# A change to a kernel

A Trainium2 kernel in raw Bass. Each change is traced through the code before it is run; then its result is given, and at the end why.

## The inputs

From the reference program:

~~~python
kernel_name = 'mk_seq_postln_d1_jaxref_r4_2d740a'
_drawn_inputs = setup_inputs
def setup_inputs(seed: int=0):
    np.random.seed(seed)
    _w = jnp.asarray
    def _L0_attn_setup():
        import jax, jax.numpy as jnp
        import numpy as np
        B, T, C = (2, 512, 512)
        NH, NKV, HD = (16, 8, 64)
        SOFTCAP = 50.0
        ROPE_BASE = 10000.0
        def _rotate_half(x):
            x1, x2 = (x[..., :x.shape[-1] // 2], x[..., x.shape[-1] // 2:])
            return jnp.concatenate((-x2, x1), axis=-1)
        def _rope_cos_sin(t, head_dim, dtype):
            inv_freq = 1.0 / ROPE_BASE ** (jnp.arange(0, head_dim, 2, dtype=jnp.int32).astype(jnp.float32) / head_dim)
            pos = jnp.arange(t, dtype=jnp.float32)
            freqs = pos[:, None] * inv_freq[None, :]
            emb = jnp.concatenate((freqs, freqs), axis=-1)
            return (jnp.cos(emb).astype(dtype)[None, None], jnp.sin(emb).astype(dtype)[None, None])
        key = jax.random.key(seed)
        ks = jax.random.split(key, 5)
        s = 0.02
        return {'X': jax.random.normal(ks[0], (B, T, C), dtype=jnp.float32), 'Wq': jax.random.normal(ks[1], (C, NH * HD), dtype=jnp.float32) * s, 'Wk': jax.random.normal(ks[2], (C, NKV * HD), dtype=jnp.float32) * s, 'Wv': jax.random.normal(ks[3], (C, NKV * HD), dtype=jnp.float32) * s, 'Wo': jax.random.normal(ks[4], (NH * HD, C), dtype=jnp.float32) * s}
    _L0_attn_in = _L0_attn_setup()
    def _L0_ffn_setup():
        import jax, jax.numpy as jnp
        import numpy as np
        EPS = 1e-07
        def per_token_quant_int8(x, eps=EPS):
            absmax = jnp.max(jnp.abs(x), axis=-1, keepdims=True)
            scale = jnp.maximum(absmax, eps) / 127.0
            q = jnp.clip(jnp.round(x / scale), -128, 127).astype(jnp.int8)
            return (q, scale)
        key = jax.random.key(seed)
        k1, k2, k3, k4 = jax.random.split(key, 4)
        B, S, IN, OUT = (4, 1024, 512, 512)
        x = jax.random.normal(k1, (B, S, IN), dtype=jnp.float32)
        weight = jax.random.randint(k2, (OUT, IN), -127, 128, dtype=jnp.int32).astype(jnp.int8)
        w_scale = jax.random.uniform(k3, (OUT, 1), dtype=jnp.float32) * 0.01 + 0.0001
        bias = jax.random.normal(k4, (OUT,), dtype=jnp.float32)
        return {'x': x, 'weight': weight, 'w_scale': w_scale, 'bias': bias}
    _L0_ffn_in = _L0_ffn_setup()
    _d = {'L0_attn_X': _L0_attn_in['X'], 'L0_attn_Wq': _L0_attn_in['Wq'], 'L0_attn_Wk': _L0_attn_in['Wk'], 'L0_attn_Wv': _L0_attn_in['Wv'], 'L0_attn_Wo': _L0_attn_in['Wo'], 'L0_ffn_weight': _L0_ffn_in['weight'], 'L0_ffn_w_scale': _L0_ffn_in['w_scale'], 'L0_ffn_bias': _L0_ffn_in['bias']}
    _x0 = _d['L0_attn_X']
    _d['L0_attn_X'] = jax.random.normal(jax.random.fold_in(jax.random.key(seed), 1), (4, 1024, 512), dtype=_x0.dtype)
    del _x0
    return _d
def setup_inputs(seed=0):
    import zlib
    import numpy as np
    out = dict(_drawn_inputs(seed))
    spreads = {}
    factors = {'L0_attn_Wq': 8.0, 'L0_attn_Wk': 8.0}
    for name, (base, spread) in spreads.items():
        noise = np.random.default_rng([zlib.crc32(name.encode()), seed]).standard_normal(out[name].shape)
        drawn = base * np.exp(spread * noise) if base else spread * noise
        out[name] = jnp.asarray(drawn.astype(out[name].dtype))
    for name, factor in factors.items():
        out[name] = (out[name] * factor).astype(out[name].dtype)
    return out
~~~

## The kernel

This version passes the check below. Parts that the changes do not touch are left out, as marked.

~~~python
from contextlib import ExitStack
import numpy as np
import concourse.bass as bass
from concourse import mybir
ALU = mybir.AluOpType
ACT = mybir.ActivationFunctionType
F32 = mybir.dt.float32
F32R = mybir.dt.float32r
BF16 = mybir.dt.bfloat16
F16 = mybir.dt.float16
I8 = mybir.dt.int8
I32 = mybir.dt.int32
AX_X = mybir.AxisListType.X
P = 128
NH, NKV, HD = 16, 8, 64
SOFTCAP = 50.0
SCORE_SCALE = 256.0 ** -0.5
ROPE_BASE = 10000.0
QUANT_EPS, LN_EPS = 1e-7, 1e-5
ROUND = 12582912.0
# ... lines 21 to 31 stand in the diff
    rope_sin: bass.AP,
    out: bass.AP,
):
    B, T, C = X.shape
    NT = T // P
    KC = C // P
    REP = NH // NKV
    KO = NH * HD // P
    QKV = (REP + 2) * HD
    NQK = REP + 1
    VW = HD + 1
    QT = NT // 2
    assert (T, C, REP, HD, KC) == (1024, 512, 2, 64, 4)
    SCORE_TILES = [[(0, 0)], [(0, 1), (0, 7)], [(0, 2), (0, 6)], [(0, 3), (0, 5)], [(0, 4), (1, 4)],
                   [(1, 0)], [(1, 1), (1, 7)], [(1, 2), (1, 6)], [(1, 3), (1, 5)]]
    NS = len(SCORE_TILES)
# ... lines 48 to 53 stand in the diff
        for head, kt in SCORE_TILES[s]:
            n = T - kt * P
            found.append((head, kt, col, n))
            col += n
# ... lines 58 to 81 stand in the diff
        sin = sb("sin", [P, NT, HD])
        ident = sb("ident", [P, P])
        ident16 = sb("ident16", [P, P], BF16)
        w_scale = sb("w_scale", [P, C])
        bias = sb("bias", [P, C])
        rot = sb("rot", [P, 2, NQK * HD])
        rot_sin = sb("rot_sin", [P, NQK * HD])
        x_in = sb("x_in", [P, XRING, C])
        z = sb("z", [P, 2, C])
        q16 = sb("q16", [P, C], BF16)
        q16T = sb("q16T", [P, KC, P], BF16)
        f16 = sb("f16", [P, C], F16)
        recip = sb("recip", [P, 2, QT, 1])
        stats = sb("stats", [P, 2, 6])
        mv = sb("mv", [P, 2, 2])
        veps = sb("veps", [P, 2])
        rstd = sb("rstd", [P, 2])
        shift = sb("shift", [P, 2])
        minus_half = sb("minus_half", [P, 1])
        eps = sb("eps", [P, 1])
        amax = sb("amax", [P, 2])
        in_scale = sb("in_scale", [P, 4])
        inv_scale = sb("inv_scale", [P, 1])
        blocks = probs[:, :, :].rearrange("p a (h c) -> p (a h) c", h=2)
        x1 = blocks[:, 0:2, :]
        ffn = blocks[:, 2:2 + FRING, :]
        q_big = blocks[:, 5, :]
        ps = ctx.enter_context(nc.psum_tensor("ps", [P, 8, 512], F32))
        S_BANK, PV_BANK, PROJ_BANK, TR_BANK = 0, 4, 6, 7
        scores = ps[:, 0:4, :].rearrange("p (a h) c -> p a (h c)", a=2)
        pv = ps[:, PV_BANK:PV_BANK + 2, 0:QT * VW].rearrange("p a (q e) -> p a q e", e=VW)
# ... lines 113 to 119 stand in the diff
        wo_raw = sem("wo_raw")
# ... lines 121 to 138 stand in the diff
        rot_mul = sem("rot_mul")
        proj_read = sem("proj_read")
        rotated = sem("rotated")
# ... lines 142 to 144 left out
        scored = sem("scored")
        capped = sem("capped")
# ... lines 147 to 153 left out
        yT_lo = sem("yT_lo")
        o_done = sem("o_done")
        x1_done = sem("x1_done")
# ... lines 157 to 180 left out
        def rows_upto(b, t):
            return b * NT + (t + 1)
        def x1_upto(b, t):
            return rows_upto(b, t) + 1
# ... lines 185 to 189 left out
        def pairs_upto(b, j, t):
            return b * (NKV * NT) + (j * NT + t + 1)
        def splits_upto(b, j, t):
            return b * (NKV * NT // 2) + (j * NT + t + 1) // 2
        def scores_upto(b, g):
            return b * (NKV * NS) + (g + 1)
        def pv_upto(b, g, head=1):
            j, s = divmod(g, NS)
            n = s + 1 + (s > MIXED or (s == MIXED and head == 1))
# ... lines 199 to 208 stand in the diff
            return (j + 2, 0) if k == NS - 1 and j + 2 < NKV else None
        def turn_in(j, k):
            return (j + 1, k - 1) if j + 1 < NKV and k >= 2 and k % 2 == 0 else None
        def pv_in(j, k):
            if k < 2:
# ... lines 214 to 271 stand in the diff
                         Wo.rearrange("(k p) n -> p k n", p=P)).then_inc(wo_raw, 16)
            sp.wait_ge(wo_hi_done, 1)
            sp.dma_start(wo_scratch[:, 0:KO * C], flat_y[:, KO * C:2 * KO * C]).then_inc(wo_stored, 16)
# ... lines 275 to 320 stand in the diff
                mm.then_inc(qk_turned, 1)
            def score(b, j, s):
                g = j * NS + s
                if s == 0:
                    pe.wait_ge(qk_ready, splits_upto(b, j, NT - 1))
                if g >= 2:
                    pe.wait_ge(capped, scores_upto(b, g - 2))
                for head, kt, col, n in strips(s):
                    keys = slice(kt * P, (kt + 1) * P)
                    done = 0
                    while done < n:
# ... lines 332 to 334 left out
                        for part in (0, 1):
                            mm = nc.tensor.matmul(scores[:, g % 2, c:c + w], qkT[:, j % 2, 2 + part, keys],
                                                  qkT[:, j % 2, head, q0:q0 + w], start=(part == 0), stop=(part == 1))
                        done += w
                mm.then_inc(scored, 1)
            def weigh(b, j, s, only):
                g = j * NS + s
                pe.wait_ge(masked, scores_upto(b, g))
# ... lines 343 to 347 left out
                if s == 0:
                    pe.wait_ge(proj_read, pairs_upto(b, j, NT - 1))
                for head, kt, col, n in strips(s):
                    if only is not None and head != only:
                        continue
                    for q in range(kt, NT):
                        c = col + (q - kt) * P
                        bank = q // QT
# ... lines 356 to 359 left out
                        mm = nc.tensor.matmul(pv[:, bank, q % QT, :], probs[:, g % PRING, c:c + P],
                                              v[:, j % 2, kt, :], start=start, stop=True, skip_group_check=True)
                mm.then_inc(pv_done, 1)
            def turn_y(b, t):
                if t == 0:
                    pe.wait_ge(head_out, heads_upto(b, NKV - 1, 1))
                if t >= 2:
                    pe.wait_ge(yT_lo, rows_upto(b, t - 2))
                for k in range(KO):
                    mm = nc.tensor.transpose(scores[:, t % 2, k * P:(k + 1) * P],
# ... lines 370 to 384 stand in the diff
                pe.wait_ge(q_done, rows_upto(b, t))
                for k in range(KC):
                    mm = nc.tensor.transpose(q16_ps[:, k * P:(k + 1) * P], q16[:, k * P:(k + 1) * P], ident16[:, :])
# ... lines 388 to 405 stand in the diff
                for j in range(NKV):
                    for k in range(NS):
                        before, behind = pv_in(j, k)
                        for at in before:
                            weigh(b, *at)
                        if at := turn_in(j, k):
                            turn_qk(b, *at)
                        score(b, j, k)
                        if at := proj_in(j, k):
                            project(b, *at)
                        for at in behind:
                            weigh(b, *at)
                weigh(b, NKV - 1, NS - 2, None)
                weigh(b, NKV - 1, NS - 1, None)
            def row_phase(b):
                turn_y(b, 0)
                for t in range(NT):
                    if t + 1 < NT:
                        turn_y(b, t + 1)
                    if t >= 2:
                        turn_q(b, t - 2)
                    project_out(b, t, 0)
# ... lines 428 to 438 stand in the diff
                next_rows_steps(first_pair, tail, b + 1, b)
            attention(B - 1)
            row_phase(B - 1)
            next_rows_steps(first_pair, tail, None, B - 1)
        @block.scalar
        def _(act):
            for k in range(KC):
                act.wait_ge(w_loaded[k], 48)
                for raw, c0, c1 in ((raw_q, 0, REP * HD), (raw_k, REP * HD, NQK * HD), (raw_v, NQK * HD, QKV)):
                    cp = nc.scalar.activation(w_split[:, 0, k, :, c0:c1],
# ... lines 449 to 465 stand in the diff
                for n, dst, src, part in ((0, 0, 0, 0), (1, 0, HD, 0), (2, 0, 0, 1), (2, HD, 0, 1)):
                    cp = nc.scalar.activation(
                        qkT[dst:dst + HD, j % 2, n, rows].rearrange("p (i c) -> p i c", i=2),
                        turned_qk[src:src + HD, :, part, :], ACT.Copy)
                cp.then_inc(qk_hi, 1)
            def cap(b, g):
                act.wait_ge(scored, scores_upto(b, g))
                if g >= PRING:
                    act.wait_ge(pv_done, pv_upto(b, g - PRING))
                nc.scalar.activation(probs[:, g % PRING, :], scores[:, g % 2, :], ACT.Tanh,
                                     scale=SCORE_SCALE / SOFTCAP).then_inc(capped, 1)
            def exponent(b, g):
                act.wait_ge(capped, scores_upto(b, g))
                nc.scalar.activation(probs[:, g % PRING, :], probs[:, g % PRING, :], ACT.Exp,
# ... lines 480 to 486 stand in the diff
                act.wait_ge(shift1, rows_upto(b, t))
                if t >= 2:
                    act.wait_ge(x2_done, rows_upto(b, t - 2))
                nc.scalar.activation(z[:, t % 2, :], x1[:, t % 2, :], ACT.Identity, bias=shift[:, 0:1],
                                     scale=rstd[:, 0:1]).then_inc(z_done, 1)
            def norm2(b, t):
# ... lines 493 to 495 left out
            def store(b, t):
                act.wait_ge(normed, rows_upto(b, t))
                act.dma_start(out_rows[b, t], ffn[:, t % FRING, :]).then_inc(out_stored[t % FRING], 16)
            def keep_q(b, t):
# ... lines 500 to 510 stand in the diff
                    for k in range(NS):
                        g = j * NS + k
# ... lines 513 to 518 stand in the diff
            def row_phase(b):
                split_y(b, 0)
                for t in range(NT):
                    if t + 1 < NT:
                        split_y(b, t + 1)
                    if t >= 4:
                        store(b, t - 4)
                    if t >= 2:
                        keep_q(b, t - 2)
                    if t >= 1:
# ... lines 529 to 554 stand in the diff
                    sub = nc.vector.tensor_tensor(
# ... lines 556 to 578 stand in the diff
                cos_t = cos[:, t, :].unsqueeze(1).unsqueeze(1).broadcast_to([P, NQK, 2, HD // 2])
                sin_t = sin[:, t, :].rearrange("p (s d) -> p s d", s=2).unsqueeze(1).broadcast_to(
                    [P, NQK, 2, HD // 2])
                turned = rot[:, t % 2, :].rearrange("p (h s d) -> p h s d", h=NQK, s=2)
                if (j, t) != (0, 0):
                    dve.wait_ge(rotated, pairs_upto(b, j, t - 1))
                nc.vector.tensor_tensor(rot_sin[:, :].rearrange("p (h s d) -> p h s d", h=NQK, s=2), swapped,
                                        sin_t, ALU.mult)
# ... lines 587 to 593 stand in the diff
            def split_qk(b, j, t):
                dve.wait_ge(qk_hi, splits_upto(b, j, t))
                rows = slice((t - 1) * P, (t + 1) * P)
                for n, hi, dst, src, part in ((0, 0, HD, 0, 0), (1, 1, HD, HD, 0), (3, 2, 0, 0, 1), (3, 2, HD, 0, 1)):
                    sub = nc.vector.tensor_tensor(
                        qkT[dst:dst + HD, j % 2, n, rows].rearrange("p (i c) -> p i c", i=2),
                        turned_qk[src:src + HD, :, part, :],
                        qkT[0:HD, j % 2, hi, rows].rearrange("p (i c) -> p i c", i=2).bitcast(F32), ALU.subtract)
                sub.then_inc(qk_ready, 1)
            def finish_head(b, j, head):
                dve.wait_ge(pv_done, pv_upto(b, j * NS + (MIXED if head == 0 else NS - 1), head))
                if (j, head) != (0, 0):
                    dve.wait_ge(head_out, heads_upto(b, j, head - 1))
                nc.vector.reciprocal(recip[:, :, :, :], pv[:, :, :, HD:VW]).then_inc(recip_done, 1)
                dve.wait_ge(recip_done, heads_upto(b, j, head))
                h = j * REP + head
                nc.vector.tensor_tensor(
                    y[:, :, h * HD:(h + 1) * HD].rearrange("p (a q) d -> p a q d", a=2), pv[:, :, :, 0:HD],
# ... lines 612 to 626 stand in the diff
                    dve.wait_ge(shift1, rows_upto(b, t - 1))
                nc.vector.bn_stats(stats[:, 0, :], x1[:, t % 2, :]).then_inc(stat1, 1)
                dve.wait_ge(stat1, rows_upto(b, t))
# ... lines 630 to 635 left out
            def quantise(b, t):
# ... lines 637 to 654 left out
                nc.vector.tensor_scalar(q16[:, :], q_big, ROUND, None, ALU.subtract).then_inc(q_done, 1)
            def rescale(b, t):
# ... lines 657 to 662 left out
            def stats2(b, t):
# ... lines 664 to 666 left out
                nc.vector.bn_stats(stats[:, 1, :], ffn[:, t % FRING, :]).then_inc(stat2, 1)
                dve.wait_ge(stat2, rows_upto(b, t))
                dve.sem_inc(wait_passed, 1)
# ... lines 670 to 684 stand in the diff
                            finish_head(b, j, 0)
                        if at := turn_in(j, k):
# ... lines 687 to 692 stand in the diff
            def row_phase(b):
                split_y(b, 0)
                for t in range(NT):
# ... lines 696 to 699 left out
                    if t >= 1:
                        quantise(b, t - 1)
                    if t >= 3:
                        stats2(b, t - 3)
                    if t >= 2:
                        rescale(b, t - 2)
# ... lines 706 to 720 stand in the diff
        def _(pool):
            nc.gpsimd.memset(minus_half[:, :], -0.5).then_inc(const_zero, 1)
            nc.gpsimd.memset(eps[:, :], LN_EPS).then_inc(const_zero, 1)
            nc.gpsimd.memset(ident[:, :], 0.0).then_inc(const_zero, 1)
            nc.gpsimd.memset(ident16[:, :], 0.0).then_inc(const_zero, 1)
            pool.wait_ge(const_zero, 4)
            for i in (ident, ident16):
                nc.gpsimd.affine_select(out=i[:, :], in_=i[:, :], compare_op=ALU.not_equal, fill=1.0, base=0,
                                        pattern=[[-1, P]], channel_multiplier=1).then_inc(const_made, 1)
            def mask(b, g):
                pool.wait_ge(exped, scores_upto(b, g))
                pool.sem_inc(wait_passed, 1)
                found = strips(g % NS)
                view = probs[:, g % PRING, 0:P]
                step = found[1][2] if len(found) > 1 else P
                diag = bass.AP(tensor=view.tensor, offset=view.offset,
                               ap=[[PRING * T, P], [step, len(found)], [1, P]])
                nc.gpsimd.affine_select(out=diag, in_=diag, compare_op=ALU.is_ge, fill=0.0, base=0,
# ... lines 739 to 748 left out
            def residual2(b, t):
                pool.wait_ge(scaled, 1 + rows_upto(b, t))
                if t >= 1:
                    pool.wait_ge(x2_done, rows_upto(b, t - 1))
                nc.gpsimd.tensor_tensor(f16[:, :], ffn[:, t % FRING, :], bias[:, :], ALU.add).then_inc(biased, 1)
# ... lines 754 to 761 stand in the diff
                for t in range(NT + 3):
                    if 0 <= t - 1 < NT:
                        inverse_std(b, t - 1, 0, mv1, veps1, rstd1, z_done)
# ... lines 765 to 768 left out
_INS = ["L0_attn_X", "L0_attn_Wq", "L0_attn_Wk", "L0_attn_Wv", "L0_attn_Wo", "L0_ffn_weight",
        "L0_ffn_w_scale", "L0_ffn_bias"]
def rope_tables(T):
    inv_freq = (1.0 / np.float32(ROPE_BASE) ** (np.arange(0, HD, 2, dtype=np.float32) / np.float32(HD))
                ).astype(np.float32)
    angle = (np.arange(T, dtype=np.float32)[:, None] * inv_freq[None, :]).astype(np.float32)
    sine = np.sin(angle).astype(np.float32)
    return np.cos(angle).astype(np.float32), np.concatenate([-sine, sine], axis=1)
def kernel(**inputs):
    import concourse.bacc as bacc
# ... lines 779 to 786 stand in the diff
    result = nc.dram_tensor("result", (B, T, C), F32, kind="ExternalOutput").ap()
    attention_block(nc, *args, result)
    r = run_bass_kernel_spmd(nc, [arrays], core_ids=[0])
    return r.results[0]["result"]
~~~

## The check

Each version is built for the chip and then run in the instruction-level simulator with its race detector on. The run must end, and the outputs must be finite and agree with the reference within bounds. A version can fail by a data race, a semaphore race, a deadlock, NaN or inf, wrong values, a read of memory that it has not written, or a refusal by the build. The simulator fills memory that was never written with NaN and refuses most reads of bytes that still belong to an earlier tile.

## Change 1, to the kernel above

~~~diff
--- before.py
+++ after.py
@@ -21,11 +21,12 @@
 def attention_block(
     nc: bass.Bass,
     X: bass.AP,
+    X_T: bass.AP,
     Wq: bass.AP,
     Wk: bass.AP,
     Wv: bass.AP,
     Wo: bass.AP,
-    ffn_weight: bass.AP,
+    ffn_weight_T: bass.AP,
     ffn_w_scale: bass.AP,
     ffn_bias: bass.AP,
     rope_cos: bass.AP,
@@ -48,6 +49,8 @@
     MIXED = 4
     PRING = 3
     XRING = 3
+    XU = 4
+    XW = T // XU
     FRING = 3
     def strips(s):
         col, found = 0, []
@@ -58,24 +61,30 @@
         return found
     wo_scratch = nc.dram_tensor("wo_split", [P, 2 * KO * C], F32, kind="Internal").ap()
     x_rows = X.rearrange("b (t p) c -> b t p c", p=P)
+    x_cols = X_T.rearrange("b (k p) (u c) -> b u p k c", p=P, c=XW)
     out_rows = out.rearrange("b (t p) c -> b t p c", p=P)
     with ExitStack() as ctx:
+        place = {}
         def sb(name, shape, dt=F32):
+            place[name] = nc.sbuf_base
             return ctx.enter_context(nc.sbuf_tensor(name, shape, dt))
+        def over(name, base, shape, dt, skip=0):
+            return nc.alloc_sbuf_tensor_at(name, shape, dt, offset=place[base] + skip)
         def sem(name):
             return ctx.enter_context(nc.semaphore(name))
         w_split = sb("w_split", [P, 2, KC, NKV, QKV], F32R)
-        xw = sb("xw", [P, 2 * KC * T], F32R)
-        xT = xw[:, :].rearrange("p (s k t) -> p s k t", s=2, k=KC)
-        wo = xw[:, :].rearrange("p (s k n) -> p s k n", s=2, k=KO)
+        xT = sb("xT", [P, 2, KC, T], F32R)
+        x_raw = over("x_raw", "xT", [P, KC, T], F32, skip=4 * KC * T)
         y = sb("y", [P, NT, NH * HD])
         qkT = sb("qkT", [P, 2, 4, T], F32R)
-        yT = qkT[:, :, :, :].rearrange("p a b t -> p a (b t)").rearrange(
-            "p a (s k n) -> p a s k n", a=2, s=2, n=P)[:, :, :, 0:KO, :]
+        wo = over("wo", "qkT", [P, 2, KO, C], F32R)
         flat_y = y[:, :, :].rearrange("p a c -> p (a c)")
         raw_q, raw_k, raw_v = (flat_y[:, c0 * KC * HD:(c0 + n) * KC * HD].rearrange("p (k c) -> p k c", k=KC)
                                for c0, n in ((0, NH), (NH, NKV), (NH + NKV, NKV)))
         v = sb("v", [P, 2, NT, VW])
+        even_y_hi = sb("even_y_hi", [P, KO, P], F32R)
+        odd_y_hi = over("odd_y_hi", "v", [P, KO, P], F32R)
+        y_lows = over("y_lows", "y", [P, NT, KO, P], F32R)
         probs = sb("probs", [P, PRING, T])
         ffn_wT = sb("ffn_wT", [P, KC, C], BF16)
         cos = sb("cos", [P, NT, HD // 2])
@@ -113,7 +122,6 @@
         turned_qk = ps[:, TR_BANK, :].rearrange("p (i n c) -> p i n c", i=2, n=2)
         q16_ps = ps[:, PV_BANK, 0:C // 2].bitcast(BF16)
         ffn_ps = ps[:, PV_BANK + 1, :]
-        ffn_turn_ps = ps[:, PV_BANK:PV_BANK + 2, :].bitcast(BF16).rearrange("p a (h c) -> p (a h) c", h=2)
         w_loaded = [sem(f"w_loaded{k}") for k in range(KC)]
         w_hi_done = sem("w_hi_done")
         w_lo_done = sem("w_lo_done")
@@ -121,18 +129,18 @@
         wo_hi_done = sem("wo_hi_done")
         wo_lo_done = sem("wo_lo_done")
         wo_stored = sem("wo_stored")
-        wo_loaded = sem("wo_loaded")
+        wo_hi_loaded = sem("wo_hi_loaded")
+        wo_lo_loaded = sem("wo_lo_loaded")
+        ones_set = sem("ones_set")
         ffn_loaded = sem("ffn_loaded")
         ffn_cast = sem("ffn_cast")
-        ffn_turned = sem("ffn_turned")
-        ffn_ready = sem("ffn_ready")
         const_loaded = sem("const_loaded")
         scales_loaded = sem("scales_loaded")
         const_zero = sem("const_zero")
         const_made = sem("const_made")
+        xT_loaded = [sem(f"xT_loaded{u}") for u in range(XU)]
         x_loaded = [sem(f"x_loaded{s}") for s in range(XRING)]
         out_stored = [sem(f"out_stored{s}") for s in range(FRING)]
-        xT_turned = sem("xT_turned")
         xT_hi = sem("xT_hi")
         xT_lo = sem("xT_lo")
         projected = sem("projected")
@@ -199,10 +207,17 @@
             return b * (NKV * (NS + 1)) + (j * (NS + 1) + n)
         def heads_upto(b, j, head):
             return b * NH + (j * REP + head + 1)
-        def x_arrived(eng, b, phase, t):
-            s = x_slot(phase, t)
-            per_seq = sum(x_slot(ph, i) == s for ph in (0, 1) for i in range(NT))
-            eng.wait_ge(x_loaded[s], b * (16 * per_seq) + 16 * x_loads(phase, t))
+        def x_arrived(eng, b, t):
+            s = t % XRING
+            eng.wait_ge(x_loaded[s], b * (16 * len(range(s, NT, XRING))) + 16 * (t // XRING + 1))
+        def parts_upto(b, u):
+            return b * XU + (u + 1)
+        def proj_bank(j, t):
+            return t % 4 if j == 0 else PROJ_BANK
+        def y_hi(t):
+            return odd_y_hi[:, :, :] if t % 2 else even_y_hi[:, :, :]
+        def y_lo(t):
+            return y_lows[:, t, :, :]
         def proj_in(j, k):
             if k < NT - 1:
                 return (j + 1, k + 1) if j + 1 < NKV else None
@@ -214,58 +229,57 @@
                 return [], [(j - 1, NS - 2 + k, None)] if j > 0 else []
             s = k - 2
             return ([(j, s, 0)], [(j, s, 1)]) if s == MIXED else ([], [(j, s, None)])
+        def split_in(j, k):
+            return k - 2 if j == NKV - 1 and 0 <= k - 2 < XU else None
         def next_rows_steps(work, tail, b, after):
-            for u in range(NT + 3):
+            for u in range(NT + 2):
                 if b is not None:
                     work(b, u)
                 if after is not None:
                     for step, t in tail.get(u, []):
                         step(after, t)
-        def x_slot(phase, t):
-            return (t + 2 * (1 - phase)) % XRING
-        def x_loads(phase, t):
-            s = x_slot(phase, t)
-            before = sum(x_slot(0, i) == s for i in range(NT if phase else t + 1))
-            return before + (sum(x_slot(1, i) == s for i in range(t + 1)) if phase else 0)
         block = ctx.enter_context(nc.Block())
         @block.sync
         def _(sp):
-            def load_x(b, phase, t):
-                sp.dma_start(x_in[:, x_slot(phase, t), :], x_rows[b, t]).then_inc(x_loaded[x_slot(phase, t)], 16)
-            def load_turned(b, first=0):
-                for t in range(first, NT):
-                    if t >= XRING:
-                        sp.wait_ge(xT_turned, rows_upto(b, t - XRING))
-                    else:
-                        sp.wait_ge(x1_done, x1_upto(b - 1, NT - XRING + t))
-                    load_x(b, 0, t)
-            def load_residual(b):
+            def load_x(b, t):
+                sp.dma_start(x_in[:, t % XRING, :], x_rows[b, t]).then_inc(x_loaded[t % XRING], 16)
+            def load_x_turned(b, u):
+                sp.dma_start(x_raw[:, :, u * XW:(u + 1) * XW], x_cols[b, u]
+                             ).then_inc(xT_loaded[u], 16)
+            def loads(b, more):
+                for t in range(XRING):
+                    sp.wait_ge(x1_done, x1_upto(b - 1, NT - 1))
+                    load_x(b, t)
+                if more:
+                    sp.wait_ge(projected, pairs_upto(b, NKV - 1, NT - 1))
+                    for u in range(XU):
+                        load_x_turned(b + 1, u)
                 sp.wait_ge(wo_stored, 32)
-                sp.wait_ge(projected, pairs_upto(b, NKV - 1, NT - 1))
-                sp.dma_start(xw[:, :].bitcast(F32), wo_scratch).then_inc(wo_loaded, 16)
-                for t in range(NT):
-                    if t >= XRING:
-                        sp.wait_ge(x1_done, x1_upto(b, t - XRING))
-                    else:
-                        sp.wait_ge(xT_turned, rows_upto(b, NT - 1))
-                    load_x(b, 1, t)
+                sp.wait_ge(scored, scores_upto(b, (NKV - 1) * NS - 1))
+                sp.dma_start(wo[:, 0, :, :].rearrange("p k n -> p (k n)").bitcast(F32),
+                             wo_scratch[:, 0:KO * C]).then_inc(wo_hi_loaded, 16)
+                sp.wait_ge(scored, scores_upto(b, NKV * NS - 1))
+                sp.dma_start(wo[:, 1, :, :].rearrange("p k n -> p (k n)").bitcast(F32),
+                             wo_scratch[:, KO * C:2 * KO * C]).then_inc(wo_lo_loaded, 16)
+                for t in range(XRING, NT):
+                    sp.wait_ge(x1_done, x1_upto(b, t - XRING))
+                    load_x(b, t)
             sp.sem_inc(x1_done, 1)
             sp.sem_inc(scaled, 1)
-            load_x(0, 0, 0)
+            load_x_turned(0, 0)
             for k in range(KC):
                 rows = slice(k * P, (k + 1) * P)
                 for raw, src in ((raw_q, Wq), (raw_k, Wk), (raw_v, Wv)):
                     sp.dma_start(raw[:, k, :], src[rows, :]).then_inc(w_loaded[k], 16)
-                if 1 + k < XRING:
-                    load_x(0, 0, 1 + k)
+            for u in range(1, XU):
+                load_x_turned(0, u)
             sp.dma_start(cos[:, :, :], rope_cos.rearrange("(t p) c -> p t c", p=P)).then_inc(const_loaded, 16)
             sp.dma_start(sin[:, :, :], rope_sin.rearrange("(t p) c -> p t c", p=P)).then_inc(const_loaded, 16)
             sp.dma_start(probs[:, 0, :].bitcast(I32)[:, 0:KC * C // 4].rearrange("p (k c) -> p k c", k=KC),
-                         ffn_weight.rearrange("(k p) c -> p k c", p=P)).then_inc(ffn_loaded, 16)
+                         ffn_weight_T.rearrange("(k p) c -> p k c", p=P)).then_inc(ffn_loaded, 16)
             sp.dma_start(w_scale[:, :], ffn_w_scale.rearrange("n a -> (a n)").partition_broadcast(P)
                          ).then_inc(scales_loaded, 16)
             sp.dma_start(bias[:, :], ffn_bias.partition_broadcast(P)).then_inc(scales_loaded, 16)
-            load_turned(0, XRING)
             sp.wait_ge(w_hi_done, KC)
             sp.wait_ge(w_lo_done, KC)
             sp.dma_start(flat_y[:, 0:KO * C].rearrange("p (k n) -> p k n", k=KO),
@@ -275,46 +289,35 @@
             sp.wait_ge(wo_lo_done, 1)
             sp.dma_start(wo_scratch[:, KO * C:2 * KO * C], flat_y[:, 0:KO * C]).then_inc(wo_stored, 16)
             with sp.Fori(0, B - 1) as b:
-                load_residual(b)
-                load_turned(b + 1)
-            load_residual(B - 1)
+                loads(b, True)
+            loads(B - 1, False)
         @block.tensor
         def _(pe):
-            def turn_ffn_weight():
-                pe.wait_ge(ffn_cast, 1)
-                w16 = probs[:, 1, :].bitcast(BF16).rearrange("p (k c) -> p k c", k=KC)
-                for ki in range(KC):
-                    for ko in range(KC):
-                        mm = nc.tensor.transpose(ffn_turn_ps[:, ki, ko * P:(ko + 1) * P],
-                                                 w16[:, ko, ki * P:(ki + 1) * P], ident16[:, :])
-                mm.then_inc(ffn_turned, 1)
-            def turn_x(b, t):
-                x_arrived(pe, b, 0, t)
-                if t >= 4:
-                    pe.wait_ge(xT_lo, rows_upto(b, t - 4))
-                for k in range(KC):
-                    mm = nc.tensor.transpose(ps[:, t % 4, k * P:(k + 1) * P],
-                                             x_in[:, x_slot(0, t), k * P:(k + 1) * P], ident[:, :])
-                mm.then_inc(xT_turned, 1)
             def project(b, j, t):
                 if j == 0:
-                    pe.wait_ge(xT_lo, rows_upto(b, t))
+                    pe.wait_ge(xT_lo, parts_upto(b, t * P // XW))
                     if t == 0:
-                        pe.wait_ge(x1_done, x1_upto(b - 1, NT - 1))
                         if isinstance(b, int) and b == 0:
                             pe.wait_ge(w_lo_done, KC)
-                if (j, t) != (0, 0):
+                        else:
+                            pe.wait_ge(yT_lo, rows_upto(b - 1, NT - 1))
+                    if t >= 4:
+                        pe.wait_ge(proj_read, pairs_upto(b, 0, t - 4))
+                else:
                     pe.wait_ge(proj_read, pairs_upto(b, j, t - 1))
                 rows = slice(t * P, (t + 1) * P)
                 for k in range(KC):
                     for a, w in ((0, 0), (0, 1), (1, 0)):
-                        mm = nc.tensor.matmul(ps[:, PROJ_BANK, 0:QKV], xT[:, a, k, rows], w_split[:, w, k, j, :],
+                        mm = nc.tensor.matmul(ps[:, proj_bank(j, t), 0:QKV], xT[:, a, k, rows],
+                                              w_split[:, w, k, j, :],
                                               start=(k == 0 and a == w == 0), stop=(k == KC - 1 and a == 1))
                 mm.then_inc(projected, 1)
             def turn_qk(b, j, t):
                 pe.wait_ge(rotated, pairs_upto(b, j, t))
                 if (j, t) != (0, 1):
                     pe.wait_ge(qk_ready, splits_upto(b, j, t - 2))
+                else:
+                    pe.wait_ge(x1_done, x1_upto(b - 1, NT - 1))
                 for i in range(2):
                     nc.tensor.transpose(turned_qk[:, i, 0, :], rot[:, i, 0:REP * HD], ident[:, :])
                     mm = nc.tensor.transpose(turned_qk[0:HD, i, 1, :], rot[:, i, REP * HD:NQK * HD], ident[:, :])
@@ -370,15 +373,19 @@
                                              y[:, t, k * P:(k + 1) * P], ident[:, :])
                 mm.then_inc(yT_turned, 1)
             def project_out(b, t, half):
-                pe.wait_ge(yT_lo, rows_upto(b, t))
+                bank = ps[:, PROJ_BANK + t % 2, :]
+                products = [(k, a, w) for k in range(KO) for a, w in ((0, 0), (0, 1), (1, 0))]
                 if t == 0:
-                    pe.wait_ge(wo_loaded, b * 16 + 16)
-                if t >= 2:
-                    pe.wait_ge(x1_done, x1_upto(b, t - 2))
-                for k in range(half * KO // 2, (half + 1) * KO // 2):
-                    for a, w in ((0, 0), (0, 1), (1, 0)):
-                        mm = nc.tensor.matmul(ps[:, PROJ_BANK + t % 2, :], yT[:, t % 2, a, k, :], wo[:, w, k, :],
-                                              start=(k == 0 and a == w == 0), stop=(k == KO - 1 and a == 1))
+                    products.sort(key=lambda p: p[2])
+                    pe.wait_ge(wo_lo_loaded if half else wo_hi_loaded, b * 16 + 16)
+                cut = (2 * KO if t == 0 else 3 * KO // 2)
+                if half == 0:
+                    pe.wait_ge(yT_lo, rows_upto(b, t))
+                    if t >= 2:
+                        pe.wait_ge(x1_done, x1_upto(b, t - 2))
+                for n, (k, a, w) in list(enumerate(products))[cut if half else 0:None if half else cut]:
+                    mm = nc.tensor.matmul(bank, (y_lo(t) if a else y_hi(t))[:, k, :], wo[:, w, k, :],
+                                          start=(n == 0), stop=(n == 3 * KO - 1))
                 if half:
                     mm.then_inc(o_done, 1)
             def turn_q(b, t):
@@ -388,18 +395,18 @@
                 mm.then_inc(q_turned, 1)
             def linear(b, t):
                 pe.wait_ge(qT_ready, rows_upto(b, t))
+                if t == 0:
+                    pe.wait_ge(ffn_cast, 1)
                 if t >= 1:
                     pe.wait_ge(scaled, 1 + rows_upto(b, t - 1))
                 for k in range(KC):
                     mm = nc.tensor.matmul(ffn_ps, q16T[:, k, :], ffn_wT[:, k, :], start=(k == 0), stop=(k == KC - 1))
                 mm.then_inc(acc_done, 1)
             def first_pair(b, u):
+                if u >= 3 and u % 2 == 1:
+                    turn_qk(b, 0, u - 2)
                 if u < NT:
-                    turn_x(b, u)
-                if u >= 4 and u % 2 == 0:
-                    turn_qk(b, 0, u - 3)
-                if 1 <= u <= NT:
-                    project(b, 0, u - 1)
+                    project(b, 0, u)
                 if u == NT + 1:
                     project(b, 1, 0)
             def attention(b):
@@ -428,11 +435,9 @@
                     if t >= 2:
                         linear(b, t - 2)
                     project_out(b, t, 1)
-            tail = {1: [(turn_q, NT - 2)], 3: [(linear, NT - 2)], 5: [(turn_q, NT - 1)], 7: [(linear, NT - 1)]}
-            pe.wait_ge(const_made, 4)
+            tail = {0: [(turn_q, NT - 2)], 2: [(linear, NT - 2)], 5: [(turn_q, NT - 1)], 7: [(linear, NT - 1)]}
+            pe.wait_ge(const_made, 2)
             next_rows_steps(first_pair, tail, 0, None)
-            turn_ffn_weight()
-            pe.wait_ge(ffn_ready, 1)
             with pe.Fori(0, B - 1) as b:
                 attention(b)
                 row_phase(b)
@@ -449,17 +454,14 @@
                                               raw[:, k, :].rearrange("p (j c) -> p j c", j=NKV), ACT.Copy)
                 cp.then_inc(w_hi_done, 1)
             def prepare_late():
-                act.wait_ge(ffn_turned, 1)
-                nc.scalar.activation(ffn_wT[:, :, :], ffn_turn_ps, ACT.Copy).then_inc(ffn_ready, 1)
                 act.wait_ge(wo_raw, 16)
                 act.wait_ge(w_lo_done, KC)
                 nc.scalar.activation(flat_y[:, KO * C:2 * KO * C].bitcast(F32R), flat_y[:, 0:KO * C],
                                      ACT.Copy).then_inc(wo_hi_done, 1)
-            def split_x(b, t):
-                act.wait_ge(xT_turned, rows_upto(b, t))
-                nc.scalar.activation(xT[:, 0, :, t * P:(t + 1) * P],
-                                     ps[:, t % 4, :].rearrange("p (k n) -> p k n", k=KC),
-                                     ACT.Copy).then_inc(xT_hi, 1)
+            def split_x(b, u):
+                act.wait_ge(xT_loaded[u], b * 16 + 16)
+                cols = slice(u * XW, (u + 1) * XW)
+                nc.scalar.activation(xT[:, 0, :, cols], x_raw[:, :, cols], ACT.Copy).then_inc(xT_hi, 1)
             def round_qk(b, j, t):
                 act.wait_ge(qk_turned, splits_upto(b, j, t))
                 rows = slice((t - 1) * P, (t + 1) * P)
@@ -480,7 +482,7 @@
                                      scale=SOFTCAP).then_inc(exped, 1)
             def split_y(b, t):
                 act.wait_ge(yT_turned, rows_upto(b, t))
-                nc.scalar.activation(yT[:, t % 2, 0, :, :],
+                nc.scalar.activation(y_hi(t),
                                      scores[:, t % 2, :].rearrange("p (k n) -> p k n", k=KO),
                                      ACT.Copy).then_inc(yT_hi, 1)
             def norm1(b, t):
@@ -500,11 +502,9 @@
                 act.wait_ge(q_turned, rows_upto(b, t))
                 nc.scalar.activation(q16T[:, :, :].rearrange("p k n -> p (k n)"), q16_ps, ACT.Copy).then_inc(qT_ready, 1)
             def first_pair(b, u):
-                if u < NT:
-                    split_x(b, u)
-                if u >= 4 and u % 2 == 0:
-                    round_qk(b, 0, u - 3)
-            def attention(b):
+                if u >= 3 and u % 2 == 1:
+                    round_qk(b, 0, u - 2)
+            def attention(b, more):
                 for s in range(FRING):
                     act.wait_ge(out_stored[s], stores_upto(b, s - FRING))
                 for j in range(NKV):
@@ -513,6 +513,8 @@
                         if at := turn_in(j, k):
                             round_qk(b, *at)
                         cap(b, g)
+                        if more and (u := split_in(j, k)) is not None:
+                            split_x(b + 1, u)
                         if g >= 1:
                             exponent(b, g - 1)
                 exponent(b, NKV * NS - 1)
@@ -529,26 +531,26 @@
                         norm1(b, t - 1)
                     if t >= 3:
                         norm2(b, t - 3)
-            tail = {0: [(store, NT - 4)], 1: [(keep_q, NT - 2)], 2: [(norm1, NT - 1), (norm2, NT - 3)],
-                    4: [(store, NT - 3)], 5: [(keep_q, NT - 1)], 6: [(norm2, NT - 2)], 8: [(store, NT - 2)],
-                    NT + 2: [(norm2, NT - 1), (store, NT - 1)]}
+            tail = {0: [(store, NT - 4), (keep_q, NT - 2)], 1: [(norm1, NT - 1), (norm2, NT - 3)],
+                    3: [(store, NT - 3)], 5: [(keep_q, NT - 1), (norm2, NT - 2)], 7: [(store, NT - 2)],
+                    NT + 1: [(norm2, NT - 1), (store, NT - 1)]}
             for s in range(FRING):
                 act.sem_inc(out_stored[s], 16)
+            for u in range(XU):
+                split_x(0, u)
             next_rows_steps(first_pair, tail, 0, None)
             prepare_late()
             with act.Fori(0, B - 1) as b:
-                attention(b)
+                attention(b, True)
                 row_phase(b)
                 next_rows_steps(first_pair, tail, b + 1, b)
-            attention(B - 1)
+            attention(B - 1, False)
             row_phase(B - 1)
             next_rows_steps(first_pair, tail, None, B - 1)
             for s in range(FRING):
                 act.wait_ge(out_stored[s], stores_upto(B, s - FRING))
         @block.vector
         def _(dve):
-            for par in range(2):
-                nc.vector.memset(v[:, par, :, HD:VW], 1.0).then_inc(const_made, 1)
             for k in range(KC):
                 dve.wait_ge(w_hi_done, k + 1)
                 for raw, c0, c1 in ((raw_q, 0, REP * HD), (raw_k, REP * HD, NQK * HD), (raw_v, NQK * HD, QKV)):
@@ -556,23 +558,26 @@
                         w_split[:, 1, k, :, c0:c1], raw[:, k, :].rearrange("p (j c) -> p j c", j=NKV),
                         w_split[:, 0, k, :, c0:c1].bitcast(F32), ALU.subtract)
                 sub.then_inc(w_lo_done, 1)
-            dve.wait_ge(const_loaded, 32)
             def prepare_late():
                 dve.wait_ge(wo_hi_done, 1)
                 nc.vector.tensor_tensor(flat_y[:, 0:KO * C].bitcast(F32R), flat_y[:, 0:KO * C],
                                         flat_y[:, KO * C:2 * KO * C], ALU.subtract).then_inc(wo_lo_done, 1)
                 dve.wait_ge(scales_loaded, 32)
                 dve.wait_ge(wo_stored, 32)
-            def split_x(b, t):
-                dve.wait_ge(xT_hi, rows_upto(b, t))
-                x_hi = xT[:, 0, :, t * P:(t + 1) * P].bitcast(F32)
-                nc.vector.tensor_tensor(xT[:, 1, :, t * P:(t + 1) * P],
-                                        ps[:, t % 4, :].rearrange("p (k n) -> p k n", k=KC), x_hi,
-                                        ALU.subtract).then_inc(xT_lo, 1)
+            def split_x(b, u):
+                dve.wait_ge(xT_hi, parts_upto(b, u))
+                cols = slice(u * XW, (u + 1) * XW)
+                nc.vector.tensor_tensor(xT[:, 1, :, cols], x_raw[:, :, cols],
+                                        xT[:, 0, :, cols].bitcast(F32), ALU.subtract).then_inc(xT_lo, 1)
+            def set_ones(b):
+                if not (isinstance(b, int) and b == 0):
+                    dve.wait_ge(o_done, rows_upto(b - 1, NT - 1))
+                nc.vector.memset(v[:, :, :, HD:VW], 1.0).then_inc(ones_set, 1)
             def rope(b, j, t):
                 n = j * NT + t
                 dve.wait_ge(projected, pairs_upto(b, j, t))
-                whole = ps[:, PROJ_BANK, 0:NQK * HD]
+                bank = ps[:, proj_bank(j, t), :]
+                whole = bank[:, 0:NQK * HD]
                 halves = whole.rearrange("p (h s d) -> p h s d", h=NQK, s=2)
                 swapped = bass.AP(tensor=whole.tensor, offset=whole.offset + HD // 2,
                                   ap=[[8 * 512, P], [HD, NQK], [-(HD // 2), 2], [1, HD // 2]])
@@ -587,7 +592,7 @@
                 if n >= 2:
                     dve.wait_ge(qk_turned, splits_upto(b, 0, n - 2 + (t + 1) % 2))
                 nc.vector.tensor_tensor(turned, halves, cos_t, ALU.mult).then_inc(rot_mul, 1)
-                nc.vector.tensor_copy(v[:, j % 2, t, 0:HD], ps[:, PROJ_BANK, NQK * HD:QKV]).then_inc(proj_read, 1)
+                nc.vector.tensor_copy(v[:, j % 2, t, 0:HD], bank[:, NQK * HD:QKV]).then_inc(proj_read, 1)
                 dve.wait_ge(rot_mul, pairs_upto(b, j, t))
                 nc.vector.tensor_tensor(rot[:, t % 2, :], rot[:, t % 2, :], rot_sin[:, :],
                                         ALU.add).then_inc(rotated, 1)
@@ -612,15 +617,14 @@
                     recip[:, :, :, :].broadcast_to([P, 2, QT, HD]), ALU.mult).then_inc(head_out, 1)
             def split_y(b, t):
                 dve.wait_ge(yT_hi, rows_upto(b, t))
-                nc.vector.tensor_tensor(yT[:, t % 2, 1, :, :],
-                                        scores[:, t % 2, :].rearrange("p (k n) -> p k n", k=KO),
-                                        yT[:, t % 2, 0, :, :].bitcast(F32), ALU.subtract).then_inc(yT_lo, 1)
+                nc.vector.tensor_tensor(y_lo(t), scores[:, t % 2, :].rearrange("p (k n) -> p k n", k=KO),
+                                        y_hi(t).bitcast(F32), ALU.subtract).then_inc(yT_lo, 1)
             def residual1(b, t):
                 dve.wait_ge(o_done, rows_upto(b, t))
-                x_arrived(dve, b, 1, t)
+                x_arrived(dve, b, t)
                 if t >= 2:
                     dve.wait_ge(z_done, rows_upto(b, t - 2))
-                nc.vector.tensor_tensor(x1[:, t % 2, :], ps[:, PROJ_BANK + t % 2, :], x_in[:, x_slot(1, t), :],
+                nc.vector.tensor_tensor(x1[:, t % 2, :], ps[:, PROJ_BANK + t % 2, :], x_in[:, t % XRING, :],
                                         ALU.add).then_inc(x1_done, 1)
                 dve.wait_ge(x1_done, x1_upto(b, t))
                 if t >= 1:
@@ -670,15 +674,15 @@
                 nc.vector.bn_aggr(mv[:, 1, :], stats[:, 1, :]).then_inc(mv2, 1)
                 shift_by(b, t, 1, rstd2, shift2)
             def first_pair(b, u):
+                if u == 0:
+                    set_ones(b)
                 if u < NT:
-                    split_x(b, u)
-                if 1 <= u <= NT:
-                    rope(b, 0, u - 1)
-                if u >= 4 and u % 2 == 0:
-                    split_qk(b, 0, u - 3)
+                    rope(b, 0, u)
+                if u >= 3 and u % 2 == 1:
+                    split_qk(b, 0, u - 2)
                 if u == NT + 1:
                     rope(b, 1, 0)
-            def attention(b):
+            def attention(b, more):
                 for j in range(NKV):
                     for k in range(NS):
                         if k == MIXED + 2:
@@ -687,6 +691,8 @@
                             split_qk(b, *at)
                         if at := proj_in(j, k):
                             rope(b, *at)
+                        if more and (u := split_in(j, k)) is not None:
+                            split_x(b + 1, u)
                         if k == 1 and j > 0:
                             finish_head(b, j - 1, 1)
                 finish_head(b, NKV - 1, 1)
@@ -706,15 +712,18 @@
                     residual1(b, t)
             def shift_last(b, t):
                 shift_by(b, t, 0, rstd1, shift1)
-            tail = {1: [(shift_last, NT - 1)], 2: [(stats2, NT - 3), (quantise, NT - 1)], 4: [(rescale, NT - 2)],
-                    6: [(stats2, NT - 2)], 7: [(rescale, NT - 1)], NT + 2: [(stats2, NT - 1)]}
+            tail = {0: [(shift_last, NT - 1), (stats2, NT - 3)], 1: [(rescale, NT - 2)], 2: [(quantise, NT - 1)],
+                    4: [(stats2, NT - 2)], 6: [(rescale, NT - 1)], NT + 1: [(stats2, NT - 1)]}
+            for u in range(XU):
+                split_x(0, u)
+            dve.wait_ge(const_loaded, 32)
             next_rows_steps(first_pair, tail, 0, None)
             prepare_late()
             with dve.Fori(0, B - 1) as b:
-                attention(b)
+                attention(b, True)
                 row_phase(b)
                 next_rows_steps(first_pair, tail, b + 1, b)
-            attention(B - 1)
+            attention(B - 1, False)
             row_phase(B - 1)
             next_rows_steps(first_pair, tail, None, B - 1)
         @block.gpsimd
@@ -754,8 +763,8 @@
                 pool.wait_ge(biased, rows_upto(b, t))
                 nc.gpsimd.tensor_tensor(ffn[:, t % FRING, :], f16[:, :], z[:, t % 2, :], ALU.add).then_inc(x2_done, 1)
             pool.wait_ge(ffn_loaded, 16)
-            nc.gpsimd.tensor_copy(probs[:, 1, :].bitcast(BF16), probs[:, 0, :].bitcast(I8)[:, 0:KC * C]
-                                  ).then_inc(ffn_cast, 1)
+            nc.gpsimd.tensor_copy(ffn_wT[:, :, :].rearrange("p k c -> p (k c)"),
+                                  probs[:, 0, :].bitcast(I8)[:, 0:KC * C]).then_inc(ffn_cast, 1)
             with pool.Fori(0, B) as b:
                 for g in range(NKV * NS):
                     mask(b, g)
@@ -779,8 +788,11 @@
     from concourse.bass_utils import run_bass_kernel_spmd
     nc = bacc.Bacc("TRN2", target_bir_lowering=False, num_devices=1)
     arrays = {name: np.ascontiguousarray(inputs[name]) for name in _INS}
-    arrays["L0_ffn_weight"] = arrays["L0_ffn_weight"].view(np.int32)
-    B, T, C = arrays["L0_attn_X"].shape
+    arrays["L0_ffn_weight"] = np.ascontiguousarray(arrays["L0_ffn_weight"].T).view(np.int32)
+    arrays = {"X": arrays.pop("L0_attn_X"), **arrays}
+    arrays = {"X": arrays.pop("X"), "X_T": None, **arrays}
+    arrays["X_T"] = np.ascontiguousarray(arrays["X"].transpose(0, 2, 1))
+    B, T, C = arrays["X"].shape
     arrays["rope_cos"], arrays["rope_sin"] = rope_tables(T)
     args = [nc.dram_tensor(name, a.shape, mybir.dt.from_np(a.dtype), kind="ExternalInput").ap()
             for name, a in arrays.items()]
~~~

### Trace

1. Hunks in order.
- Signature: adds X_T and ffn_weight_T.
- Constants: XU=4, XW=256, and the view x_cols.
- SBUF: xw becomes xT, with x_raw over its low half. wo lies over qkT, odd_y_hi over v, y_lows over y; even_y_hi is new.
- ffn_turn_ps and its semaphores go. wo_hi_loaded, wo_lo_loaded, ones_set and xT_loaded[u] arrive.
- Helpers: x_arrived, parts_upto, proj_bank (banks 0-3 for j=0), y_hi, y_lo, split_in.
- SP: loads() replaces load_turned and load_residual.
- PE: turn_x and turn_ffn_weight go; project, turn_qk, project_out, linear and the tail change; const_made is waited to 2.
- ACT: prepare_late loses its ffn lines; split_x is per part; split_y and the tail change.
- DVE: split_x, set_ones, rope bank, split_y, tail.
- Pool: casts directly into ffn_wT.
- Host: transposes X and the weight.

2. Host arguments. The dict order becomes X, X_T, Wq, Wk, Wv, Wo, weight, scale, bias, cos, sin, matching the signature. The transposed int8 weight viewed as int32 is [512,128], and `"(k p) c -> p k c"` puts W[c, k*128+p] at ffn_wT[p,k,c], which `q16T[:, k, :]` contracts correctly.

3. Does SBUF fit? w_split 65536; xT, y and qkT 3x32768; v 4160; even_y_hi 4096; probs 12288; ffn_wT 4096; cos and sin 3072; idents 768; w_scale and bias 4096; rot and rot_sin 2304; x_in 6144; z 4096; q16, q16T and f16 3072. That is 212032. Small tensors, padded to 32 bytes, add about 384, giving 212416. The Trainium skill's SBUF page gives about 208 KiB usable. It fits by about 400 bytes.

4. Overlays. x_raw's skip is 4*4*1024=16384, exactly xT[:,1]. wo is 32768 bytes over qkT's 32768. odd_y_hi is 4096 over 4160. y_lows[:,t] is the same 4096 bytes as y[:,t,:].

5. x_raw and xT. The DMA for b+1 waits `projected, pairs_upto(b, NKV - 1, NT - 1)`, so PE's last reads of both halves are over. ACT waits xT_loaded[u] at (b+1)*16+16. DVE waits xT_hi and subtracts in place, element on element. PE waits xT_lo with part t//2: t=0 gives 1, t=3 gives 2, t=7 gives 4. Ordered.

6. wo over qkT. The high half is qkT[:,0], last used for j=6. SP waits for scored through g=62, the last step of j=6; j=7 uses parity 1. The low half waits for g=71. At t=0 the products are sorted by w, so the first 16 use wo[:,0] alone and half 1 waits wo_lo_loaded. `start=(n == 0)` and n==23 bracket the sum. Reloading qkT for b+1 comes through turn_qk, behind project_out on PE, where matmuls complete in order.

7. y_hi and y_lo. y_lo(t) is written after yT_turned for t, so y[:,t] has been read. y_hi(t+1) waits turn_y(t+1), issued behind project_out(t-1). odd_y_hi over v is first written after all weigh matmuls. v is restored after project_out(7): set_ones waits o_done and rope waits projected. Nobody waits on ones_set, but weigh waits proj_read for t=7, incremented by a DVE copy behind the memset; the VectorE queue is strict FIFO.

8. PSUM banks. project(b+1,0,0) waits yT_lo for row 7, freeing banks 0-3. For t=4, proj_read of t=0 frees bank 0. score g=0 waits qk_ready for t=7, behind rope(7) on DVE. Bank 7 is first reused by turn_qk(0,1), which waits x1_done for NT-1, and bank 6 by project(1,0) later on PE. At b=0 that target is 1, supplied by SP's sem_inc.

9. Can the new step order deadlock? rope(2) needs qk_turned=1, from turn_qk(1) at u=3, after project(2) and needing only rotated(1). rope(4) needs turn_qk(3) at PE's u=5; project(4) before it needs only proj_read(0). At u=9 turn_qk(7) precedes project(1,0). In the tail, quantise 7 (DVE u=2) feeds turn_q 7 (u=5), keep_q 7 (u=5), linear 7 (u=7) and rescale 7 (DVE u=6, before rope 7). linear 7 sits behind project(7), which needs only proj_read(3). No cycle.

10. x_in ring. Slots 0, 1 and 2 get 3, 3 and 2 loads, as x_arrived counts. The load for t=3 waits x1_done of t=0; a new sequence waits x1_done of the old row 7. Closed.

11. The removed ffn steps. Formerly Pool cast probs[:,0] into probs[:,1], PE waited ffn_cast and transposed, and ACT's prepare_late waited ffn_turned before attention. That chain put ACT's first write of probs behind Pool's read. Removed with it: ACT's ffn_turned wait and PE's ffn_cast wait ahead of attention.

12. What guards probs[:,0] now? SP's DMA still puts the int8 weight there, and Pool reads it: `nc.gpsimd.tensor_copy(ffn_wT..., probs[:, 0, :].bitcast(I8)[:, 0:KC * C]).then_inc(ffn_cast, 1)`. ACT's cap(0,0) writes `probs[:, g % PRING, :]` at g=0, the same slot, all 4096 bytes. It waits only scored=1, since g<PRING skips pv_done.

13. Does scored reach ffn_cast indirectly? score(0,0,0) waits qk_ready=4, from DVE split_qk, from ACT qk_hi and PE qk_turned, from rotated and projected, from xT_lo and w_lo_done. PE's const_made wait to 2 is met by Pool's affine_selects, issued before the cast. None names ffn_loaded or ffn_cast.

14. Do ACT's own earlier waits help? prepare_late waits wo_raw and w_lo_done. The wo_raw DMA is issued after the weight DMA, but it says nothing about Pool's read. `pe.wait_ge(ffn_cast, 1)` now stands in linear at t==0, in row_phase, after every cap of sequence 0. Pool's mask waits exped, which is downstream of cap and cannot order it.

15. So Pool's read is unordered with ACT's Tanh write of probs[:,0]. The cast usually ends far earlier in time, so values would probably be right, but no semaphore path exists. The ffn_wT read by PE is itself guarded.

16. Weighing: overlays, banks and step order close. The remaining fault is the missing order on probs slot 0 at the first cap of the first sequence, absent on every schedule and visible to a race detector. The forecast is a data race between GpSimd's int8 read (or the weight DMA) and ScalarE's write.

Verdict before the run: it fails with a data race (chance of passing: 10 in 100).

### Result

The version failed with a data race.

~~~text
RaceCondition: Single-core race (core 0)
WRITE(probs) without proper synchronization with prior op READ(probs) which is Pool instruction #12, but this WRITE is only synchronized with Pool instructions through #11.
Prior Instruction I-9843 :  PL TensorCopy wait:S[ffn_loaded]>=16 out=[dt.bfloat16@ffn_wT_set:[[2048, 128], [1, 2048]]] in=[dt.int8@probs_set:[[12288, 128], [1, 2048]]]  update:S[ffn_cast]++1
Current Instruction I-5787 : ACT Activation wait:S[scored]>=R[Activation_tmp_5784] out=[dt.float32@probs_set:[[3072, 128], [1, 1024]]] in=[dt.float32@ps_set:[[4096, 128], [1, 1024]], 0, 0.00125, 0] func=ActivationFunctionType.Tanh  update:S[capped]++1
~~~

## Trying a fix

Step 12 of the trace found this fault: Pool instruction #12 is the I-9843 TensorCopy that reads probs, and I-5787 is the `ACT.Tanh` write in `cap`, ordered only behind Pool through #11. ScalarE needs `ffn_cast` before its first cap.

~~~diff
--- before.py
+++ after.py
@@ -455,4 +455,5 @@
                 cp.then_inc(w_hi_done, 1)
             def prepare_late():
+                act.wait_ge(ffn_cast, 1)
                 act.wait_ge(wo_raw, 16)
                 act.wait_ge(w_lo_done, KC)
~~~

ACT's `prepare_late` runs once, ahead of every `cap`, so the wait orders Pool's read, and through `ffn_loaded` the weight DMA, before slot 0 is rewritten. Pool's copy needs nothing from ACT there, so no cycle arises. The semaphore has one increment, so its second waiter changes no count, and no space is added. The main risk is a second fault in the overlays or the new tail order that this one hid; the printed waits appear to close those. Chance of passing: 88 in 100.

The patched version passed the check.

The pass confirms that one wait closes the reported race and that no second fault showed under the check; the patched version was not run on a chip. The patch cures the fault and keeps the whole change. With the int8 weight staged in slot 0, the first cap has to wait for the cast; beyond that, the patch also holds ScalarE's `wo` rounding in `prepare_late` behind the cast, which the fault did not require. Placing the wait in `cap` at g=0 would leave the rounding free, but the printed code calls for no other mend.

## Why change 1 failed

A staging slot may be rewritten once its last reader is done, so where that reader is a compute instruction, as Pool's cast is here, the slot's first ordinary writer needs a path from that reader's completion. Before the change, PE's `ffn_cast` wait in `turn_ffn_weight` and ACT's `ffn_turned` wait in `prepare_late` gave it. The rule comes from the code and the message, and the Trainium skill's overview calls unsynced concurrent access to the same memory a real hazard. A chip has no order here either: a late cast would read tanh bytes as weights. Timing probably hides it (not run).

The trace in hindsight. The forecast was right, by the right cause. Steps 11 to 14 decided it and hold: the removed wait chain, the shared slot 0, and `cap(0,0)` gated by `scored` alone. Step 9 is wrong in its three uses of "only". `turn_qk(0,1)` also waits `x1_done` for the previous sequence's last row, as step 8 says, and `project` for j=0 also waits `xT_lo`. These waits are met by work issued earlier, so its finding of no cycle stands. Recounted: 212032 + 384 = 212416 bytes, about 400 under the usable space; `qk_ready` reaches 4; the first 16 products at t=0 use the high half of `wo`. The alternative in step 16, the weight DMA against ScalarE, is not the pair reported; Pool's read is. The patched version, which differs only in the added wait, settles under the check the doubts on space, overlays, banks and step order. Step 15's view that values would probably be right is a guess, not run.

To carry over. When a staging step is removed from a buffer borrowed from a later phase, list the waits that went with it and check that the buffer's first ordinary writer is still ordered, directly or through other waits, behind the last reader of the staged data. A wait placed at the consumer of the converted copy protects the source slot only if the slot's next writer is itself ordered behind that wait.
